# A change to a kernel

A Trainium2 kernel in raw Bass. Each change is traced through the code before it is run; then its result is given, and at the end why.

## The inputs

From the reference program:

~~~python
kernel_name = 'mk_flamingo_gated_d4_seqx_r8_97fbf6'
~~~

The reference program's inputs, by name, type and shape:

~~~text
x: float32 [2, 512, 128]
ctx_1024: float32 [2, 77, 128]
mask_1x1xSxS2_bk1: bool [1, 1, 512, 77]
mask_BxSx1_ik1: int32 [2, 512, 1]
g_xattn: float32 [4]
g_ffn: float32 [4]
L0_xattn_Wq: float32 [128, 128]
L0_xattn_Wk: float32 [128, 128]
L0_xattn_Wv: float32 [128, 128]
L0_xattn_Wp: float32 [128, 128]
L0_xattn_bp: float32 [128]
L0_xattn_lq1: float32 [4]
L0_xattn_lk1: float32 [4]
L0_xattn_lq2: float32 [4]
L0_xattn_lk2: float32 [4]
L0_xattn_subln_w: float32 [8]
L0_ffn_router_w: float32 [128, 8]
L0_ffn_w1: float32 [8, 128, 512]
L0_ffn_w2: float32 [8, 512, 128]
L1_xattn_Wq: float32 [128, 128]
L1_xattn_bq: float32 [128]
L1_xattn_Wk: float32 [128, 128]
L1_xattn_bk: float32 [128]
L1_xattn_Wv: float32 [128, 128]
L1_xattn_bv: float32 [128]
L1_xattn_Wo: float32 [128, 128]
L1_xattn_bo: float32 [128]
L1_ffn_W_r: float32 [128, 128]
L1_ffn_W_k: float32 [128, 128]
L1_ffn_W_v: float32 [128, 128]
L1_ffn_mu_r: float32 [128]
L1_ffn_mu_k: float32 [128]
L2_xattn_Wq: float32 [128, 128]
L2_xattn_bq: float32 [128]
L2_xattn_Wk: float32 [128, 128]
L2_xattn_bk: float32 [128]
L2_xattn_Wv: float32 [128, 128]
L2_xattn_bv: float32 [128]
L2_xattn_Wo: float32 [128, 128]
L2_xattn_bo: float32 [128]
L2_ffn_router_w: float32 [8, 128]
L2_ffn_router_bias: float32 [8]
L2_ffn_sw1: float32 [128, 256]
L2_ffn_sw3: float32 [128, 256]
L2_ffn_sw2: float32 [256, 128]
L2_ffn_ew1: float32 [8, 128, 128]
L2_ffn_ew2: float32 [8, 128, 128]
L3_xattn_Wq: float32 [128, 128]
L3_xattn_bq: float32 [128]
L3_xattn_Wk: float32 [128, 128]
L3_xattn_bk: float32 [128]
L3_xattn_Wv: float32 [128, 128]
L3_xattn_bv: float32 [128]
L3_xattn_Wo: float32 [128, 128]
L3_xattn_bo: float32 [128]
L3_ffn_mosa_router_w: float32 [128, 8]
L3_ffn_mosa_wqkv: float32 [128, 8, 192]
L3_ffn_mosa_wo: float32 [512, 128]
L3_ffn_dense_wqkv: float32 [128, 8, 192]
L3_ffn_dense_wo: float32 [512, 128]
~~~

## The kernel

This version passes the check below. Parts that the changes do not touch are left out, as marked.

~~~python
from contextlib import ExitStack
import numpy as np
import concourse.bass as bass
from concourse import mybir
F32 = mybir.dt.float32
I32 = mybir.dt.int32
U8 = mybir.dt.uint8
BF16 = mybir.dt.bfloat16
ALU = mybir.AluOpType
ACT = mybir.ActivationFunctionType
AX = mybir.AxisListType
D = 128
B = 2
T = 512
N = B * T
# ... lines 16 to 25 left out
ATTN = [dict(layer=0, nsub=4, nh=8, scale=0.5),
        dict(layer=2, nsub=2, nh=8, scale=8 ** -0.5),
        dict(layer=3, nsub=2, nh=4, scale=128 ** -0.5)]
# ... lines 29 to 45 left out
def centre_bank(i, b):
    return 5 if b and i in PREFETCHED else 2 * b
NHD = 8
HP = 64
# ... lines 50 to 94 left out
def signals(c):
    units = B * c["nsub"]
    parts = units * len(c["chunks"])
    own = len(DVE_CHUNKS[ATTN.index(c)])
    masked = c["layer"] == 2
    return dict(wide=1, keys=1, k_placed=1, values=B, v_placed=B, query=units, q_placed=units,
# ... lines 101 to 107 stand in the diff
    name = "by_dve" if j in own else "by_act"
    return name, before(a, name) + len(mine) * u + mine.index(j) + 1
POOL_SET = dict(mhalf=1, first=8, iota=9, ones=17, mbias=18, mask3=19, last=25)
def before(a, name):
    return sum(signals(c)[name] for c in ATTN[1:a])
# ... lines 113 to 123 left out
COLS = columns(("g", 8), ("lq1", 4), ("lk1", 4), ("lq2", 4), ("lk2", 4), ("subln", 1), ("bp", 1),
               ("bv2", 1), ("bv3", 1), ("bo1", 1), ("bo2", 1), ("bo3", 1), ("bq1", 1), ("mur", 1), ("muk", 1),
# ... lines 126 to 194 left out
def build(nc, A, out):
    with ExitStack() as ctx:
        sems = {}
        def S(name):
            if name not in sems:
                sems[name] = ctx.enter_context(nc.semaphore(name))
            return sems[name]
        def sb(name, shape, dt=F32):
            return ctx.enter_context(nc.sbuf_tensor(name, shape, dt))
        PS = ctx.enter_context(nc.psum_tensor("PS", [128, 8, 512], F32))
# ... lines 205 to 214 left out
        wf1 = sb("wf1", [128, 3, 128])
# ... lines 216 to 229 left out
        mask3f = sb("mask3", [128, N])
# ... lines 231 to 237 left out
        def V(name, p=128, j=None):
            lo, hi = COLS[name]
            return cols[0:p, lo:hi] if j is None else cols[0:p, lo + j:lo + j + 1]
# ... lines 241 to 244 left out
        sq = sb("sq", [128, B, T])
        xc = sb("xc", [128, B, T])
# ... lines 247 to 251 left out
        tg = sb("tg", [128, 8])
        small = sb("small", [128, 16])
# ... lines 254 to 270 left out
        PTB = sb("PTB", [128, 8, T])
# ... lines 272 to 275 left out
        OT = sb("OT", [128, B, 2, T])
# ... lines 277 to 285 left out
        yb = sb("yb", [128, B, T])
# ... lines 287 to 310 left out
        QK = [wmoe[:, r * 2 * T:(r + 1) * 2 * T].rearrange("p (j t) -> p j t", j=2) for r in range(2)]
        PR = [wmoe[:, (2 + r) * 2 * T:(3 + r) * 2 * T].rearrange("p (z t) -> p z t", z=2) for r in range(2)]
        PTR = [PTB[:, 2 * r:2 * r + 2] for r in range(2)]
        SW = [den[:, 2 * r:2 * r + 2] for r in range(2)]
# ... lines 315 to 340 left out
        xb = [x[:, b * T:(b + 1) * T] for b in range(B)]
# ... lines 342 to 356 left out
        lot = {name: n for n, group in enumerate(loads) for name, _ in group}
        @block.sync
        def _(sp):
            for n, group in enumerate(loads):
                if n == lot["wm"]:
                    sp.wait_ge(S("x_ready"), 2 * 6)
                if n == lot["ew1"]:
# ... lines 364 to 367 left out
                    sp.wait_ge(S("x_ready"), 2)
                for name, dst in group:
                    shape = dst.shape
# ... lines 371 to 383 left out
                    sp.dma_start(dst, src).then_inc(S(f"loaded_{n}"), 16)
# ... lines 385 to 397 left out
            for b in range(B):
                sp.wait_ge(S("x_ready"), 2 * 8 + b + 1 - 2)
# ... lines 400 to 412 left out
        def _(pe):
            def mm(o, l, r, start=True, stop=True):
                return nc.tensor.matmul(o, l, r, start=start, stop=stop, skip_group_check=True)
            def keep_clock(bank, *widths):
                for w in widths:
                    mm(PS[:, bank, 0:w], ident, cst[:, 0:w])
            def ln_centre(i, b):
                if i > 0:
                    pe.wait_ge(S("x_ready"), 2 * i + b - 1)
                else:
                    arrived(pe, *(("first", "x0") if b == 0 else ("x1",)))
                mm(PS[:, centre_bank(i, b), :], C("center"), xb[b]).then_inc(S("ln_centered"), 1)
            def ln_variance(i, b):
                pe.wait_ge(S("ln_act"), 2 * (2 * i + b) + 1)
                for t in range(TB):
                    last = mm(PS[:, spread_bank(i, b), t:t + 1], sq[:, b, t * 128:(t + 1) * 128], C("mean"))
                last.then_inc(S("ln_var"), 1)
            def ln_spread(i, b):
                pe.wait_ge(S("ln_rstd"), 2 * i + b + 1)
                for t in range(TB):
                    last = nc.tensor.transpose(PS[:, spread_bank(i, b), t * 128:(t + 1) * 128],
                                               rstd[:, b, t:t + 1].to_broadcast([128, 128]), ident)
# ... lines 435 to 444 stand in the diff
                nsub, chunks = c["nsub"], c["chunks"]
                s_ = lambda n: S("at_" + n)
                arrived(pe, f"wa{c['layer']}", "ctx8")
                pe.wait_ge(s_("wide"), a)
                for s in range(nsub):
                    last = mm(PS[:, KBANK[a], s * 154:s * 154 + 154], WIDE[a][:, 1, s * 128:(s + 1) * 128], ctxr[:, :, 0:SK])
                if vbias:
                    last = mm(PS[:, KBANK[a], 400:401], w[:, 3, :], V(vbias))
                last.then_inc(s_("keys"), 1)
                for b in range(B):
                    for j, (c0, m) in enumerate(chunks):
# ... lines 456 to 458 left out
            def attention0():
# ... lines 460 to 508 left out
                def project(b):
                    pe.wait_ge(S("l0_att_done"), b + 1)
                    mm(PS[:, 7, :], wa0[:, 3, :], att[:, b, :]).then_inc(S("l0_projected"), 1)
# ... lines 512 to 524 left out
                for part in (ln_variance, ln_spread):
                    if part is ln_spread:
                        arrived(pe, "const")
                        keep_clock(7, 512)
                    for b in range(B):
                        part(0, b)
                pe.wait_ge(S("ln_h"), 1)
                query(0, 7)
                pe.wait_ge(S("ln_h"), 2)
                query(1, 3)
                pe.wait_ge(S("ln_act"), 4)
# ... lines 536 to 547 left out
                for u in range(NU):
# ... lines 549 to 564 left out
                    elif u == 7:
                        project(0)
# ... lines 567 to 571 left out
                        pe.wait_ge(S("l0_o_placed"), u)
                    weigh(u, 0)
                    if u > 0:
# ... lines 575 to 581 stand in the diff
                pe.wait_ge(S("l0_taken"), NU - 1)
                turn_sums(NU - 1)
                ln_centre(1, 0)
                keep_clock(2, 512)
                ln_variance(1, 0)
                keep_clock(2, 512, 512)
                turn(1)
                ln_spread(1, 0)
# ... lines 590 to 596 stand in the diff
                chunks = c["chunks"]
                s_ = lambda n: S("at_" + n)
                layernorm(i)
                pe.wait_ge(s_("k_placed"), before(a, "k_placed") + 1)
                for b in range(B):
                    pe.wait_ge(S("ln_h"), 2 * i + b + 1)
                    if b == 1:
                        pe.wait_ge(s_("v_placed"), before(a, "v_placed") + 2)
                    for s in range(nsub):
                        mm(PS[:, 4 + 2 * b + s, :], WIDE[a][:, 0, s * 128:(s + 1) * 128], h[b]).then_inc(s_("query"), 1)
                units = [(b, s) for b in range(B) for s in range(nsub)]
                pe.wait_ge(S("pool_set"), POOL_SET["ones"])
                def scores(u, tiles):
                    b, s = units[u]
                    if s == 0 and tiles[0] == 0:
                        if a == 1:
                            pe.wait_ge(s_("k_built"), nsub * (b + 1))
                        pe.wait_ge(s_("q_placed"), before(a, "q_placed") + nsub * (b + 1))
# ... lines 615 to 619 left out
                    for t in tiles:
                        for g in range(4):
                            strip = slice(32 * g, 32 * g + 32)
                            last = mm(PS[:, g, (t - tiles[0]) * n:(t - tiles[0]) * n + n], QA[strip, nsub * b + s, t * 128:(t + 1) * 128],
                                      KA[a][strip, b, s, :])
                    last.then_inc(s_("scores"), 1)
                def turn_keys(u, *js):
                    if u == 0 and js[0] == 0:
                        pe.wait_ge(s_("q_placed"), before(a, "q_placed") + nsub * B)
                    for j in js:
                        if j >= 3:
# ... lines 631 to 637 stand in the diff
                    first = 3 if a == 1 else 2
                    done = before(a, "exps") + (TB if a == 1 else 2) * u
                    pe.wait_ge(s_("exps"), done + (3 if a == 1 else 1))
                    for j in js:
                        for t in range(first):
                            turned(j, t)
                    pe.wait_ge(s_("exps"), done + (4 if a == 1 else 2))
                    for j in js:
                        for t in range(first, TB):
                            last = turned(j, t)
                        last.then_inc(s_("turned_keys"), 1)
                def weigh(u, j):
                    b, s = units[u]
# ... lines 651 to 653 left out
                    if j == 0 and u > 0:
                        pe.wait_ge(s_("o_taken"), before(a, "o_taken") + u)
# ... lines 656 to 658 left out
                                  VA[a][0:m, b, s % 2, j, :], start=(j == 0 and t == 0), stop=(j == len(chunks) - 1))
                    if j == len(chunks) - 1:
                        last.then_inc(s_("weighed"), 1)
# ... lines 662 to 668 stand in the diff
                    last.then_inc(s_("turned"), 1)
                def project(b):
                    pe.wait_ge(s_("att_done"), before(a, "att_done") + b + 1)
                    mm(PS[:, 7, :], w[:, 3, :], att[:, b, :]).then_inc(s_("projected"), 1)
                def ending(b):
                    yield lambda: turn(b)
                    yield lambda: project(b)
                todo = []
                def step():
                    if todo:
                        todo.pop(0)()
                if a == 1:
                    scores(0, (0, 1))
                    scores(0, (2, 3))
                    keep_clock(4, 512, 512, 512, 512)
                else:
                    scores(0, range(TB))
                    keep_clock(4, 512, 512)
                for u in range(len(units)):
                    more = u + 1 < len(units)
# ... lines 689 to 706 left out
                    step()
                    if units[u][1] == nsub - 1:
                        todo += ending(units[u][0])
                    if units[u][0] == 1 and u + 1 < len(units):
                        step()
                ln_centre(i + 1, 0)
                step()
                ln_variance(i + 1, 0)
                step()
# ... lines 716 to 722 stand in the diff
                    if b == 0:
                        ln_centre(1, 1)
                    else:
                        ln_variance(1, 1)
                        keep_clock(2, 512)
                        ln_spread(1, 1)
                        keep_clock(2, 512)
                    pe.wait_ge(S("ln_h"), 2 + b + 1)
# ... lines 731 to 737 left out
                pe.wait_ge(S("at_k_placed"), 1)
                keep_clock(0, 512)
# ... lines 740 to 742 left out
                keep_clock(0, 512, 512)
                for t in range(NT):
                    pe.wait_ge(S("moe_G"), t + 1)
                    pe.wait_ge(S("moe_parts"), t // TB + 1)
                    for n, part in enumerate(hparts):
                        for k in range(2):
                            last = mm(PS[:, k, :], part[:, t * 128:(t + 1) * 128], GB[:, t % 2, k * 512:(k + 1) * 512],
# ... lines 750 to 753 left out
                pe.wait_ge(S("at_k_placed"), 2)
# ... lines 755 to 781 left out
                def combine(e):
                    pe.wait_ge(S("moe_GT"), e + 1)
                    for n, part in enumerate(eparts):
                        pe.wait_ge(S("moe_eo"), 3 * e + n + 1)
                        for k in range(2):
                            last = mm(PS[:, 2 + k, :], part[:, e % 2 * 128:e % 2 * 128 + 128], GB[:, e % 2, k * 512:(k + 1) * 512],
# ... lines 788 to 797 left out
            def linear():
                arrived(pe, "rows", "wa1")
                for b in range(B):
                    for j, bias in ((1, "bk1"), (2, "bv1")):
                        o = PS[0:SK, 4, (j - 1) * 256 + b * 128:(j - 1) * 256 + b * 128 + 128]
                        mm(o, ctxr[:, b, 0:SK], wa1[:, j, :], stop=False)
                        last = mm(o, C("ones", 1)[:, 0:SK], R(bias), start=False)
# ... lines 805 to 811 left out
                for b in range(B):
                    pe.wait_ge(S("ln_h"), 2 * 2 + b + 1)
# ... lines 814 to 820 left out
                for b in range(B):
                    pe.wait_ge(S("lin_rec"), b + 1)
                    for t in range(TB):
                        last = nc.tensor.transpose(PS[:, 2 * b + 1, t * 128:(t + 1) * 128],
                                                   xc[:, b, t * 128:(t + 1) * 128], ident)
                    last.then_inc(S("lin_bcast"), 1)
                for b in range(B):
                    pe.wait_ge(S("lin_att"), b + 1)
                    mm(PS[:, 6 + b, :], wa1[:, 3, :], att[:, b, :]).then_inc(S("lin_proj"), 1)
            def rwkv():
# ... lines 831 to 841 stand in the diff
                arrived(pe, "sw13", "sw2", "ew1", "ew2")
                def ups(n):
# ... lines 844 to 853 left out
                def downs(n):
                    j, b = divmod(n, 2)
                    if j < 2:
                        pe.wait_ge(S("ex_prod"), n + 1)
                        mm(PS[:, b, :], sw2[:, j, :], PTB[:, n, :], start=(j == 0), stop=False).then_inc(S("ex_down"), 1)
# ... lines 859 to 866 left out
                    for t in range(TB):
                        last = mm(PS[:, 4 + n % 4, t * 128:(t + 1) * 128], PTB[:, 4 + n % 4, t * 128:(t + 1) * 128],
# ... lines 869 to 875 left out
                pe.wait_ge(S("ln_h"), 2 * 5 + 1)
# ... lines 877 to 880 left out
                ln_spread(5, 1)
                pe.wait_ge(S("ln_h"), 2 * 5 + 2)
# ... lines 883 to 892 left out
            def final_layer():
# ... lines 894 to 931 left out
                def turn(n):
                    pe.wait_ge(S("d_exps"), 2 * tiles_done(n))
                    if n == 0:
                        pe.wait_ge(S("ln_h"), 2 * 7 + 2)
# ... lines 936 to 1038 left out
                def bank7_free(f):
# ... lines 1040 to 1046 left out
                    elif before7[1] == "y":
                        pe.wait_ge(S("x_ready"), 2 * 7 + 1)
# ... lines 1049 to 1061 left out
                keep_clock(3, 512, 512)
                pe.wait_ge(S("ln_h"), 2 * 7 + 1)
# ... lines 1064 to 1072 left out
                keep_clock(3, 512, 512)
                pe.wait_ge(S("d_swap"), 4)
                scores(0)
                ln_spread(7, 1)
                pe.wait_ge(S("d_v_placed"), 2)
                values(2, 6)
                pe.wait_ge(S("ln_h"), 2 * 7 + 2)
# ... lines 1080 to 1083 left out
                for n in range(NS):
# ... lines 1085 to 1088 left out
                    if n == 1:
                        keep_clock(6, 512)
# ... lines 1091 to 1116 left out
        def _(act):
            A_ = nc.scalar.activation
            def ln_squares(i, b):
                act.wait_ge(S("ln_centered"), 2 * i + b + 1)
                A_(sq[:, b, :], PS[:, centre_bank(i, b), :], ACT.Square).then_inc(S("ln_act"), 1)
                nc.scalar.copy(xc[:, b, :], PS[:, centre_bank(i, b), :]).then_inc(S("ln_act"), 1)
# ... lines 1123 to 1125 left out
            def bias(name, s):
                at = COLS[name][0] - COLS["bq2"][0] + s
                return padded[:, at:at + 1]
            def context(a, kbias, kfunc, obias):
                nsub = ATTN[a]["nsub"]
                s_ = lambda n: S("at_" + n)
                act.wait_ge(s_("keys"), before(a, "keys") + 1)
                act.wait_ge(S("bias_padded"), 16 * 4)
                A_(small[:, 11 + a:12 + a], PS[:, KBANK[a], 400:401], ACT.Identity, bias=V(obias))
                for s in range(nsub):
                    src = PS[:, KBANK[a], s * 154:s * 154 + 154]
# ... lines 1137 to 1142 stand in the diff
                s_ = lambda n: S("at_" + n)
                layernorm(i)
                for b in range(B):
                    for s in range(nsub):
                        act.wait_ge(s_("query"), before(a, "query") + nsub * b + s + 1)
                        A_(QA[:, nsub * b + s, :], PS[:, 4 + 2 * b + s, :], ACT.Identity,
# ... lines 1149 to 1162 stand in the diff
                    A_(tile, tile, ACT.Exp, scale=c["scale"]).then_inc(s_("exps"), 1)
                def half_weights(u, half):
                    act.wait_ge(s_("diffs"), 2 * u + half + 1)
                    tiles = WQS[u % 2][:, 2 * half:2 * half + 2, 0:c["rows"]]
                    A_(tiles, tiles, ACT.Exp, scale=c["scale"]).then_inc(s_("exps"), 1)
                def copy(u, j):
                    m = chunks[j][1]
                    act.wait_ge(s_("turned_keys"), before(a, "turned_keys") + u * len(chunks) + j + 1)
# ... lines 1171 to 1177 left out
                for u, (b, s) in enumerate(units):
                    more = u + 1 < len(units)
# ... lines 1180 to 1189 left out
                    else:
                        for j in range(len(chunks)):
                            copy(u, j)
# ... lines 1193 to 1207 stand in the diff
                    nc.scalar.copy(QA0[:, u, :], PS[0:WIDE0, bank, :]).then_inc(S("l0_q_placed"), 1)
                def weights(u, c):
                    for g in range(NG):
                        m = chunk0(g, c)[1]
                        act.wait_ge(S("l0_turned_scores"), 6 * u + 3 * c + g + 1)
                        A_(P0[3 * c + g][0:m, :], PS[0:m, 3 + g, :], ACT.Exp, scale=0.5).then_inc(S("l0_exps"), 1)
# ... lines 1214 to 1222 stand in the diff
                def sums(u):
                    act.wait_ge(S("l0_weighed"), u + 1)
                    nc.scalar.copy(oT, PS[0:WIDE0, 6, :]).then_inc(S("l0_o_placed"), 1)
                for u in range(4 * B):
# ... lines 1227 to 1229 left out
                    if u > 0:
                        sums(u - 1)
# ... lines 1232 to 1243 stand in the diff
                    act.wait_ge(S("moe_logits"), b + 1)
                    nc.scalar.copy(hparts[0][:, b * T:(b + 1) * T], PS[:, 4 + b, :])
                    nc.scalar.copy(left_h[b], PS[:, 4 + b, :]).then_inc(S("moe_htok"), 1)
                act.wait_ge(S("moe_choice"), 1)
                A_(rt[:, 2, :], rt[:, 1, :], ACT.Exp).then_inc(S("moe_exp"), 1)
                context(1, "bk2", ACT.Identity, "bo2")
# ... lines 1250 to 1256 left out
                for e in range(E):
                    act.wait_ge(S("moe_up"), e + 1)
                    if e >= 2:
                        act.wait_ge(S("moe_down"), e - 1)
                    A_(hid[:, e % 2, :], PS[:, 4 + e % 2, :], ACT.Gelu_apprx_tanh).then_inc(S("moe_gelu"), 1)
# ... lines 1262 to 1284 stand in the diff
                A_(rt[:, 0, :], PS[:, 6, 0:64], ACT.Sigmoid).then_inc(S("ex_sig"), 1)
                for n in range(20):
# ... lines 1287 to 1291 left out
                    A_(PTB[:, 4 + n % 4, :], PS[:, 2 + n % 2, :],
                       ACT.Silu if n < 4 else ACT.Gelu).then_inc(S("ex_act"), 1)
            def final_layer():
                def pair(r):
# ... lines 1296 to 1298 left out
                    for j in range(2):
                        act.wait_ge(S("d_pair"), 2 * r + j + 1)
                        A_(QK[r % 2][:, j, :], PS[:, at + j, :], ACT.Copy,
                           scale=(HP ** -0.5, 1.0)[j]).then_inc(S("d_raw"), 1)
# ... lines 1303 to 1311 left out
                def exps(n):
# ... lines 1313 to 1319 left out
                    for k, t in enumerate(TURNS[i]):
                        for z in range(2):
                            A_(PR[n % 2][:, z, to:to + (t + 1) * 128],
                               PS[:, ring_banks("turn", n).start + z, to:to + (t + 1) * 128], ACT.Exp,
                               bias=mxd[:, n % 2, k, z:z + 1],
                               accum_out=dend[:, r % 2, t, z:z + 1]).then_inc(S("d_exps"), 1)
                        to += (t + 1) * 128
                def turned(n):
# ... lines 1328 to 1336 left out
                def sparse(b, s):
# ... lines 1338 to 1345 left out
                    elif s == "slots":
                        act.wait_ge(S("sp_taken"), made(b, s))
                        A_(sps[:, 0, :], slot[:, 8:16], ACT.Exp, scale=-1.0).then_inc(S("sp_exps"), 1)
                    elif s == "scores":
                        act.wait_ge(S("sp_diff"), 1)
                        A_(spp, sdiff, ACT.Exp, scale=HP ** -0.5).then_inc(S("sp_exps"), 1)
                def filler(f):
                    if f is None or f[0] == "spread":
# ... lines 1354 to 1375 left out
                for n in range(NS):
# ... lines 1377 to 1381 left out
                    turned(n)
# ... lines 1383 to 1389 left out
                        pair(n // 3 + 2)
                act.wait_ge(S("d_spread"), PAIRS)
# ... lines 1392 to 1397 stand in the diff
            moe()
            linear()
# ... lines 1400 to 1405 left out
        def _(dve):
# ... lines 1407 to 1411 left out
            def ln_scale(i, b):
                k = 2 * i + b + 1
                dve.wait_ge(S("ln_bcast"), k)
                dve.wait_ge(S("ln_act"), 2 * k)
                v.tensor_tensor(h[b], xc[:, b, :], PS[:, spread_bank(i, b), :], ALU.mult).then_inc(S("ln_h"), 1)
            def layernorm(i):
                for part in (ln_eps, ln_scale):
                    for b in range(B):
                        part(i, b)
            def widen(dst, src, width):
# ... lines 1422 to 1429 stand in the diff
                nh, chunks = c["nh"], c["chunks"]
                s_ = lambda n: S("at_" + n)
                vm = C("vmask8" if nh == 8 else "vmask16").rearrange("p (c f) -> p c f", f=64)
                full = [j for j, (_, m) in enumerate(chunks) if m == 128]
                for b in range(B):
                    dve.wait_ge(s_("values"), before(a, "values") + b + 1)
# ... lines 1436 to 1445 left out
            def attention(a, i, layer):
                c = ATTN[a]
                nsub, nh = c["nsub"], c["nh"]
# ... lines 1449 to 1451 left out
                units = [(b, s) for b in range(B) for s in range(nsub)]
# ... lines 1453 to 1466 left out
                def differences(u):
                    m = mx[:].rearrange("p z n -> p (z n)").rearrange("p (g t) -> p g t", t=TB)
                    src = PS[:, 0:4, 0:TB * SK].rearrange("p g (t k) -> p g t k", k=SK)
                    dve.wait_ge(s_("scores"), before(a, "scores") + u + 1)
                    link(v.tensor_reduce(m, src, AX.X, ALU.max))
                    if u > 1:
                        dve.wait_ge(s_("turned_keys"), before(a, "turned_keys") + len(chunks) * (u - 1))
# ... lines 1474 to 1479 left out
                def take(u):
                    b, s = units[u]
                    dve.wait_ge(s_("weighed"), before(a, "weighed") + u + 1)
# ... lines 1483 to 1487 left out
                    dst = OT[:, b, 0, :].rearrange("p (t f) -> p t f", t=TB)[:, :, 64 * z:64 * z + 64]
                    v.tensor_tensor(heads(dst), heads(o[:, :, 0:64]), share, ALU.mult).then_inc(s_("o_taken"), 1)
                def place(b):
# ... lines 1491 to 1500 stand in the diff
                        todo.pop(0)()
                def copy(u, j):
                    m = chunks[j][1]
                    dve.wait_ge(s_("turned_keys"), before(a, "turned_keys") + u * len(chunks) + j + 1)
# ... lines 1505 to 1510 left out
                for u, (b, s) in enumerate(units):
                    more = u + 1 < len(units)
# ... lines 1513 to 1521 left out
                    step()
                    take(u)
                    if s == nsub - 1:
                        todo += [lambda b=b: place(b), lambda b=b: add(b)]
                    if b == 1 and u + 1 < len(units):
                        step()
                step()
                ln_eps(i + 1, 0)
                step()
                ln_scale(i + 1, 0)
                while todo:
                    step()
            def attention0():
# ... lines 1535 to 1568 left out
                def take(u):
# ... lines 1570 to 1578 left out
                    dst = ot0[:, b, :, 64 * z:64 * z + 72]
                    if s < 2:
                        v.tensor_tensor(heads(dst), sums, share, ALU.mult).then_inc(S("l0_taken"), 1)
                    else:
                        second = OT[:, b, 1, 0:TB * 72].rearrange("p (t f) -> p t f", t=TB)
                        link(v.tensor_tensor(heads(second), sums, share, ALU.mult))
                        v.scalar_tensor_tensor(dst, second, small[:, 4:5], dst, ALU.mult, ALU.add).then_inc(S("l0_taken"), 1)
# ... lines 1586 to 1593 left out
                def scale(b):
# ... lines 1595 to 1597 left out
                                    ALU.mult).then_inc(S("l0_rms_done"), 1)
                def place(b):
# ... lines 1600 to 1607 stand in the diff
                    ln_eps(0, b)
                keys(1)
                for b in range(B):
# ... lines 1611 to 1618 left out
                for u in range(NU):
                    if u + 1 < NU:
                        maxima(u + 1, 1)
                    if u == 7:
                        place(0)
                    if u + 1 < NU:
                        add_max(u + 1)
                    if u + 2 < NU:
                        maxima(u + 2, 0)
                    if u > 0:
                        take(u - 1)
                    if u == 5:
                        mean_squares(0)
                    elif u == 6:
                        scale(0)
                    elif u == 7:
                        add(0)
                take(NU - 1)
                mean_squares(1)
                ln_eps(1, 0)
                scale(1)
                ln_scale(1, 0)
                place(1)
# ... lines 1642 to 1650 left out
            def moe():
# ... lines 1652 to 1700 left out
                for e in range(E):
# ... lines 1702 to 1706 left out
                    hi, mid, lo = (part[:, e % 2 * 128:e % 2 * 128 + 128] for part in eparts)
# ... lines 1708 to 1715 left out
                for b in range(B):
                    link(v.tensor_tensor(yb[:, b, :], gateb[:, b * T:(b + 1) * T], PS[:, 2 + b, :], ALU.mult))
                    residual(b, 4)
            def linear():
# ... lines 1720 to 1730 left out
                for b in range(B):
                    dve.wait_ge(S("lin_q"), b + 1)
                    link(v.tensor_scalar(qf[:, b, :], PS[:, 6 + b, :], V("bq1"), 8 ** -0.5, ALU.add, ALU.mult))
                    v.tensor_scalar(qf[:, b, :], qf[:, b, :], 0.0, 1e-6, ALU.max, ALU.add).then_inc(S("lin_qf"), 1)
                for b in range(B):
# ... lines 1736 to 1738 left out
                    widen(xc[:, b, :], rmsr[:, b, :, :], 8).then_inc(S("lin_rec"), 1)
                for b in range(B):
                    dve.wait_ge(S("lin_bcast"), b + 1)
# ... lines 1742 to 1762 stand in the diff
                ln_eps(5, 1)
                ln_scale(5, 1)
                def routing():
                    dve.wait_ge(S("ex_sig"), 1)
                    link(v.tensor_tensor(rt[:, 1, :], rt[:, 0, :], V("rbias"), ALU.add))
# ... lines 1768 to 1783 left out
                for n in range(4):
# ... lines 1785 to 1788 left out
                    v.tensor_tensor(PTB[:, n, :], PTB[:, 4 + n, :], PS[:, 4 + n % 2, :],
                                    ALU.mult).then_inc(S("ex_prod"), 1)
                dve.wait_ge(S("ex_comb"), 1)
                for n in range(4, 20):
# ... lines 1793 to 1796 left out
                    for t in range(TB):
                        at = (b * TB + t) * 8 + e
                        part, total = PS[:, 4 + n % 4, t * 128:(t + 1) * 128], htok[:, b * TB + t, :]
                        if e == 0:
                            last = v.tensor_scalar(total, part, rt[:, 9, at:at + 1], None, ALU.mult)
                        else:
                            last = v.scalar_tensor_tensor(total, part, rt[:, 9, at:at + 1], total, ALU.mult, ALU.add)
                    last.then_inc(S("ex_summed"), 1)
                for b in range(B):
                    dve.wait_ge(S("ex_whole"), b + 1)
                    v.scalar_tensor_tensor(xb[b], PS[:, b, :], tg[:, 6:7], xb[b], ALU.mult,
                                           ALU.add).then_inc(S("x_ready"), 1)
            def final_layer():
                v.memset(wk, 0.0).then_inc(S("sp_marks"), 1)
                def maxima(n):
# ... lines 1812 to 1823 left out
                    for k, t in enumerate(TURNS[i]):
# ... lines 1825 to 1874 left out
                def sparse(b, s):
# ... lines 1876 to 1924 left out
                    elif s == "y":
                        dve.wait_ge(S("last_y"), b + 1)
                        v.scalar_tensor_tensor(xb[b], PS[:, 7 if b == 0 else ring_banks("turn", NS - 2).start, :], tg[:, 7:8], xb[b], ALU.mult,
                                               ALU.add).then_inc(S("x_ready"), 1)
# ... lines 1929 to 1967 left out
            for n in range(2):
                to = wqk0[:, n].rearrange("p (s g r) -> p s g r", s=4, g=NG)
                of = wa0[:, n].rearrange("p (s r) -> p s r", s=4)
                v.tensor_copy(to[:, :, 0:2, 0:12], of[:, :, 0:24].rearrange("p s (g r) -> p s g r", g=2)).then_inc(S("l0_widened"), 1)
                v.tensor_copy(to[:, :, 2, 0:8], of[:, :, 24:32]).then_inc(S("l0_widened"), 1)
            arrived(dve, "cols", "first")
            link(v.tensor_tensor(small[:, 8:12], V("lq1"), V("lk1"), ALU.mult))
            v.tensor_reduce(small[:, 0:1], small[:, 8:12], AX.X, ALU.add).then_inc(S("lam_dots"), 1)
            dve.wait_ge(S("lam_dots"), 1)
            link(v.tensor_tensor(small[:, 8:12], V("lq2"), V("lk2"), ALU.mult))
            v.tensor_reduce(small[:, 1:2], small[:, 8:12], AX.X, ALU.add).then_inc(S("lam_dots"), 1)
            dve.wait_ge(S("gates"), 2)
# ... lines 1980 to 1982 left out
            link(v.tensor_scalar(small[:, 6:7], V("mur"), -1.0, 1.0, ALU.mult, ALU.add))
            link(v.tensor_scalar(small[:, 7:8], V("muk"), -1.0, 1.0, ALU.mult, ALU.add))
            dve.wait_ge(S("gates"), 2)
# ... lines 1986 to 1996 left out
        def _(pool):
# ... lines 1998 to 2009 left out
            def build(b):
                if b == 0:
                    pool.wait_ge(S("at_k_placed"), 1)
# ... lines 2013 to 2023 left out
            def final_layer():
                layernorm(7)
                def first_keys():
                    keys_, turned = QK[0][:, 1, :], SW[0][:, 1, :]
# ... lines 2028 to 2031 left out
                    g.tensor_tensor(keys_, keys_, turned, ALU.add).then_inc(S("d_roped"), 1)
                def rope(r):
                    qk, turned = QK[r % 2], SW[r % 2]
                    table = lambda name: C3(name).unsqueeze(1).to_broadcast([128, 2, T])
                    pool.wait_ge(S(f"d_moved_{r % 2}"), 64 * ((r + r % 2) // 2))
                    g.tensor_tensor(turned, turned, table("ropes"), ALU.mult).then_inc(S("d_roped"), 1)
                    g.tensor_tensor(qk, qk, table("ropec"), ALU.mult).then_inc(S("d_roped"), 1)
                    pool.wait_ge(S("d_roped"), 3 * r + 1)
                    g.tensor_tensor(qk, qk, turned, ALU.add).then_inc(S("d_roped"), 1)
                pool.wait_ge(S("pool_set"), POOL_SET["last"])
                first_keys()
                def sparse_rope():
                    turned = trig[:, 2:4]
# ... lines 2045 to 2047 left out
                    g.tensor_tensor(turned, turned, table(1), ALU.mult).then_inc(S("sp_roped"), 1)
                    g.tensor_tensor(sqk, sqk, table(0), ALU.mult).then_inc(S("sp_roped"), 1)
                    pool.wait_ge(S("sp_roped"), 2)
                    g.tensor_tensor(sqk, sqk, turned, ALU.add).then_inc(S("sp_roped"), 1)
# ... lines 2052 to 2076 left out
            pool.wait_ge(S("x_ready"), 2)
# ... lines 2078 to 2085 left out
            g.tensor_copy(mask3f[:], mask3).then_inc(S("pool_set"), 1)
            layernorm(2)
            layernorm(3)
            pool.wait_ge(S("x_ready"), 2 * 4)
# ... lines 2090 to 2169 left out
~~~

## The check

Each version is built for the chip and then run in the instruction-level simulator with its race detector on. The run must end, and the outputs must be finite and agree with the reference within bounds. A version can fail by a data race, a semaphore race, a deadlock, NaN or inf, wrong values, a read of memory that it has not written, or a refusal by the build. The simulator fills memory that was never written with NaN and refuses most reads of bytes that still belong to an earlier tile.

## Change 1, to the kernel above

~~~diff
--- before.py
+++ after.py
@@ -101,7 +101,7 @@
                 k_built=units, scores=units * (2 if masked else 1), left=units * TB,
                 max_taken=units * TB, pool_diffs=units * TB, exps=units * (TB if masked else 2),
                 turned_keys=parts, by_dve=units * own, by_act=parts - units * own,
-                weighed=units, o_taken=units, turned=B, att_done=B, projected=B, y_placed=B)
+                weighed=units, o_taken=units, turned=B, att_done=B, projected=B)
 def copied(a, u, j):
     own, all_ = DVE_CHUNKS[a], range(len(ATTN[a]["chunks"]))
     mine = [k for k in all_ if (k in own) == (j in own)]
@@ -435,10 +435,10 @@
                 last.then_inc(S("ln_bcast"), 1)
             def layernorm(i):
                 for part in (ln_centre, ln_variance, ln_spread):
-                    if part is ln_spread:
-                        pe.wait_ge(S("ln_act"), 4 * i + 2)
-                        keep_clock(centre_bank(i, 0), 512, 256)
                     for b in range(B):
+                        if part is ln_spread and b == 1:
+                            pe.wait_ge(S("ln_act"), 4 * i + 2)
+                            keep_clock(centre_bank(i, 0), 256)
                         part(i, b)
             def context(a, w, vbias):
                 c = ATTN[a]
@@ -575,7 +575,7 @@
                         if u + 1 < NU:
                             pe.wait_ge(S("l0_added"), u + 2)
                         else:
-                            pe.wait_ge(S("l0_y_placed"), 1)
+                            pe.wait_ge(S("x_ready"), 1)
                         turn_sums(u - 1)
                 weigh(NU - 1, 1)
                 keep_clock(2, 512)
@@ -590,7 +590,7 @@
                 keep_clock(2, 512)
                 project(1)
                 keep_clock(2, 512, 512)
-                pe.wait_ge(S("l0_y_placed"), B)
+                pe.wait_ge(S("x_ready"), B)
             def attention(a, i, w):
                 c = ATTN[a]
                 nsub, nh = c["nsub"], c["nh"]
@@ -631,7 +631,7 @@
                             name, count = copied(a, u, j - 2)
                             pe.wait_ge(s_(name), count)
                         elif j == 2 and u == 3:
-                            pe.wait_ge(s_("y_placed"), before(a, "y_placed") + 1)
+                            pe.wait_ge(S("x_ready"), 2 * i + 1)
                     turned = lambda j, t: nc.tensor.transpose(
                         PS[0:chunks[j][1], TURNED_BANK[a][j], t * 128:(t + 1) * 128],
                         WQS[u % 2][:, t, chunks[j][0]:chunks[j][0] + chunks[j][1]], ident)
@@ -662,7 +662,7 @@
                 def turn(b):
                     pe.wait_ge(s_("o_taken"), before(a, "o_taken") + nsub * (b + 1))
                     if b == 1:
-                        pe.wait_ge(s_("y_placed"), before(a, "y_placed") + 1)
+                        pe.wait_ge(S("x_ready"), 2 * i + 1)
                     for t in range(TB):
                         last = nc.tensor.transpose(PS[:, 7, t * 128:(t + 1) * 128], OT[:, b, 0, t * 128:(t + 1) * 128],
                                                    ident)
@@ -716,7 +716,7 @@
                 ln_spread(i + 1, 0)
                 while todo:
                     step()
-                pe.wait_ge(s_("y_placed"), before(a, "y_placed") + B)
+                pe.wait_ge(S("x_ready"), 2 * i + 2)
             def moe():
                 arrived(pe, "rw0")
                 for b in range(B):
@@ -831,11 +831,11 @@
                 layernorm(3)
                 arrived(pe, "wf1")
                 for b in range(B):
-                    pe.wait_ge(S("mix_in"), 2 * b + 1)
+                    pe.wait_ge(S("mix_in"), b + 1)
+                    mm(PS[:, 5 + 2 * b, :], wf1[:, 1, :], sq[:, b, :]).then_inc(S("mix_up"), 1)
+                for b in range(B):
+                    pe.wait_ge(S("mix_in"), B + b + 1)
                     mm(PS[:, 4 + 2 * b, :], wf1[:, 0, :], xc[:, b, :]).then_inc(S("mix_up"), 1)
-                    pe.wait_ge(S("mix_in"), 2 * b + 2)
-                    mm(PS[:, 5 + 2 * b, :], wf1[:, 1, :], sq[:, b, :]).then_inc(S("mix_up"), 1)
-                for b in range(B):
                     pe.wait_ge(S("mix_k2"), b + 1)
                     mm(PS[:, 2 * b, :], wf1[:, 2, :], att[:, b, :]).then_inc(S("mix_v"), 1)
             def experts():
@@ -1137,6 +1137,9 @@
                     dst = (kT if a == 1 else KA3)[:, s, :]
                     last = A_(dst, src, kfunc, bias=bias(kbias, s))
                 last.then_inc(s_("k_placed"), 1)
+            def biased(b, column, made_, done):
+                act.wait_ge(S("bias_scaled"), made_)
+                A_(xb[b], xb[b], ACT.Identity, bias=small[:, column:column + 1]).then_inc(S(done), 1)
             def attention(a, i, qbias):
                 c = ATTN[a]
                 nsub = c["nsub"]
@@ -1149,14 +1152,6 @@
                            bias=bias(qbias, s)).then_inc(s_("q_placed"), 1)
                 units = [(b, s) for b in range(B) for s in range(nsub)]
                 chunks = c["chunks"]
-                def project(b):
-                    act.wait_ge(s_("projected"), before(a, "projected") + b + 1)
-                    A_(yb[:, b, :], PS[:, 7, :], ACT.Identity, bias=small[:, 11 + a:12 + a]).then_inc(s_("y_placed"), 1)
-                todo = []
-                def step():
-                    if todo:
-                        todo.pop(0)()
-                nothing = lambda: None
                 def weights(u, t):
                     act.wait_ge(s_("pool_diffs"), TB * u + t + 1)
                     tile = WQS[u % 2][:, t, :]
@@ -1193,15 +1188,9 @@
                         if more:
                             for half in range(2):
                                 half_weights(u + 1, half)
-                    step()
-                    if s == nsub - 1:
-                        todo += [nothing]
-                        todo += [lambda b=b: project(b)]
-                    if b == 1 and u + 1 < len(units):
-                        step()
+                    if a == 1 and u < B:
+                        biased(u, 10, 3, "at_biased")
                 ln_squares(i + 1, 0)
-                while todo:
-                    step()
             def attention0():
                 def place(u, bank):
                     act.wait_ge(S("l0_query"), u + 1)
@@ -1214,9 +1203,6 @@
                 def root(b):
                     act.wait_ge(S("l0_rms_eps"), b + 1)
                     A_(rmsr[:, b, :, :], rms[:, b, :].rearrange("p (t n) -> p t n", t=TB), ACT.Sqrt).then_inc(S("l0_rms_r"), 1)
-                def project(b):
-                    act.wait_ge(S("l0_projected"), b + 1)
-                    A_(yb[:, b, :], PS[:, 7, :], ACT.Identity, bias=V("bp")).then_inc(S("l0_y_placed"), 1)
                 layernorm(0)
                 for u, bank in enumerate((7, 3, 6, 7, 6)):
                     place(u, bank)
@@ -1232,12 +1218,11 @@
                     weights(u, 1)
                     if u == 6:
                         root(0)
-                    elif u == 7:
-                        project(0)
+                    elif 2 <= u < 4:
+                        biased(u - 2, 14, 1, "l0_biased")
                 sums(4 * B - 1)
                 ln_squares(1, 0)
                 root(1)
-                project(1)
             def moe():
                 ln_squares(1, 1)
                 for b in range(B):
@@ -1262,23 +1247,25 @@
             def linear():
                 layernorm(2)
                 for b in range(B):
+                    biased(b, 15, 2, "lin_biased")
+                act.wait_ge(S("at_k_placed"), 1)
+                A_(small[:, 10:11], small[:, 12:13], ACT.Identity, scale=tg[:, 2:3]).then_inc(S("bias_scaled"), 1)
+                for b in range(B):
                     act.wait_ge(S("lin_num"), b + 1)
                     nc.scalar.copy(yb[:, b, :], PS[:, 2 * b, :]).then_inc(S("lin_numc"), 1)
-                for b in range(B):
-                    act.wait_ge(S("lin_proj"), b + 1)
-                    act.wait_ge(S("lin_att"), b + 1)
-                    A_(yb[:, b, :], PS[:, 6 + b, :], ACT.Identity, bias=V("bo1")).then_inc(S("lin_y"), 1)
             def rwkv():
                 layernorm(3)
-                for b in range(B):
-                    act.wait_ge(S("ln_h"), 2 * 3 + b + 1)
-                    for mu, dst in ((0, xc), (1, sq)):
+                A_(small[:, 8:9], small[:, 6:7], ACT.Sigmoid)
+                for mu, dst in ((1, sq), (0, xc)):
+                    for b in range(B):
+                        act.wait_ge(S("ln_h"), 2 * 3 + b + 1)
                         A_(dst[:, b, :], hp[:, b, 0:T], ACT.Identity, scale=small[:, 6 + mu:7 + mu]).then_inc(S("mix_previous"), 1)
                 for b in range(B):
-                    act.wait_ge(S("mix_up"), 2 * b + 1)
+                    act.wait_ge(S("mix_up"), b + 1)
+                    A_(PTB[:, b, :], PS[:, 5 + 2 * b, :], ACT.Relu).then_inc(S("mix_act"), 1)
+                for b in range(B):
+                    act.wait_ge(S("mix_up"), B + b + 1)
                     A_(yb[:, b, :], PS[:, 4 + 2 * b, :], ACT.Sigmoid).then_inc(S("mix_act"), 1)
-                    act.wait_ge(S("mix_up"), 2 * b + 2)
-                    A_(PTB[:, b, :], PS[:, 5 + 2 * b, :], ACT.Relu).then_inc(S("mix_act"), 1)
             def experts():
                 ln_squares(5, 1)
                 act.wait_ge(S("ex_logits"), 1)
@@ -1392,6 +1379,9 @@
                 nc.scalar.copy(sdiff, PS[:, 7, :]).then_inc(S("d_taken"), 1)
             arrived(act, "cols")
             A_(tg[:], V("g"), ACT.Tanh).then_inc(S("gates"), 1)
+            act.wait_ge(S("gates"), 1)
+            for n, name in enumerate(("bp", "bo1")):
+                A_(small[:, 14 + n:15 + n], V(name), ACT.Identity, scale=tg[:, n:n + 1]).then_inc(S("bias_scaled"), 1)
             act.wait_ge(S("lam_dots"), 2)
             A_(small[:, 2:4], small[:, 0:2], ACT.Exp).then_inc(S("gates"), 1)
             attention0()
@@ -1422,8 +1412,8 @@
                 n = src.shape[2]
                 return v.tensor_copy(dst.rearrange("p (t n w) -> p t n w", t=TB, n=n),
                                      src.unsqueeze(3).to_broadcast([128, TB, n, width]))
-            def residual(b, gate):
-                v.scalar_tensor_tensor(xb[b], yb[:, b, :], tg[:, gate:gate + 1], xb[b], ALU.mult,
+            def residual(b, gate, of=None):
+                v.scalar_tensor_tensor(xb[b], yb[:, b, :] if of is None else of, tg[:, gate:gate + 1], xb[b], ALU.mult,
                                        ALU.add).then_inc(S("x_ready"), 1)
             def context(a):
                 c = ATTN[a]
@@ -1491,10 +1481,14 @@
                     dve.wait_ge(s_("turned"), before(a, "turned") + b + 1)
                     v.tensor_copy(att[:, b, :], PS[:, 7, :]).then_inc(s_("att_done"), 1)
                 def add(b):
-                    dve.wait_ge(s_("y_placed"), before(a, "y_placed") + b + 1)
+                    dve.wait_ge(s_("projected"), before(a, "projected") + b + 1)
                     if a == 2:
-                        link(v.tensor_tensor(yb[:, b, :], yb[:, b, :], mask3f[:, b * T:(b + 1) * T], ALU.mult))
-                    residual(b, layer)
+                        link(v.scalar_tensor_tensor(yb[:, b, :], PS[:, 7, :], small[:, 13:14], mask3f[:, b * T:(b + 1) * T],
+                                                    ALU.add, ALU.mult))
+                        residual(b, layer)
+                    else:
+                        dve.wait_ge(S("at_biased"), b + 1)
+                        residual(b, layer, PS[:, 7, :])
                 todo = []
                 def step():
                     if todo:
@@ -1600,8 +1594,9 @@
                     dve.wait_ge(S("l0_turned"), b + 1)
                     v.tensor_scalar(att[:, b, :], PS[:, 7, :], small[:, 5:6], None, ALU.mult).then_inc(S("l0_att_done"), 1)
                 def add(b):
-                    dve.wait_ge(S("l0_y_placed"), b + 1)
-                    residual(b, 0)
+                    dve.wait_ge(S("l0_projected"), b + 1)
+                    dve.wait_ge(S("l0_biased"), b + 1)
+                    residual(b, 0, PS[:, 7, :])
                 dve.wait_ge(S("l0_keys"), 1)
                 keys(0)
                 for b in range(B):
@@ -1742,21 +1737,29 @@
                     dve.wait_ge(S("lin_numc"), b + 1)
                     v.tensor_tensor(att[:, b, :], yb[:, b, :], PS[:, 2 * b + 1, :], ALU.mult).then_inc(S("lin_att"), 1)
                 for b in range(B):
-                    dve.wait_ge(S("lin_y"), b + 1)
-                    residual(b, 1)
+                    dve.wait_ge(S("lin_proj"), b + 1)
+                    dve.wait_ge(S("lin_biased"), b + 1)
+                    residual(b, 1, PS[:, 6 + b, :])
             def rwkv():
                 layernorm(3)
-                for b in range(B):
+                def mixed(mu, b):
+                    dst = (xc, sq)[mu]
                     dve.wait_ge(S("ln_h"), 2 * 3 + b + 1)
-                    for mu, dst in ((0, xc), (1, sq)):
-                        dve.wait_ge(S("mix_previous"), 2 * b + mu + 1)
-                        v.scalar_tensor_tensor(dst[:, b, :], h[b], V("mur" if mu == 0 else "muk"), dst[:, b, :],
-                                               ALU.mult, ALU.add).then_inc(S("mix_in"), 1)
-                for b in range(B):
-                    dve.wait_ge(S("mix_act"), 2 * b + 2)
+                    dve.wait_ge(S("mix_previous"), B * (1 - mu) + b + 1)
+                    v.scalar_tensor_tensor(dst[:, b, :], h[b], V("mur" if mu == 0 else "muk"), dst[:, b, :],
+                                           ALU.mult, ALU.add).then_inc(S("mix_in"), 1)
+                def squared(b):
+                    dve.wait_ge(S("mix_act"), b + 1)
                     v.tensor_tensor(att[:, b, :], PTB[:, b, :], PTB[:, b, :], ALU.mult).then_inc(S("mix_k2"), 1)
+                mixed(1, 0)
+                mixed(1, 1)
+                mixed(0, 0)
+                squared(0)
+                mixed(0, 1)
+                squared(1)
                 for b in range(B):
                     dve.wait_ge(S("mix_v"), b + 1)
+                    dve.wait_ge(S("mix_act"), B + b + 1)
                     link(v.tensor_tensor(yb[:, b, :], yb[:, b, :], PS[:, 2 * b, :], ALU.mult))
                     residual(b, 5)
             def experts():
~~~

### Trace

1. The diff, hunk by hunk.
- `signals`: the name `y_placed` goes.
- PE `layernorm`: `keep_clock` on `centre_bank(i, 0)` moves between the two `ln_spread` calls, one matmul of 256 columns.
- PE `attention0`, twice: waits on `l0_y_placed` become waits on `x_ready` (1, then B).
- PE `attention`, three places: `y_placed` becomes `x_ready` 2i+1, 2i+1 and 2i+2.
- PE `rwkv`: up matmuls are reordered, banks 5, 7, then 4, 6; `mix_in` counts change.
- ACT: new `biased` writes `xb[b]` in place; the `project` functions and the `lin_y` evacuation go; `small` columns 8, 10, 14, 15 are written; new semaphores are `bias_scaled`, `l0_biased`, `lin_biased`, `at_biased`.
- DVE: `residual` may read PSUM directly (bank 7, or 6+b); the `add` functions wait on `projected`; `rwkv` is reordered.

2. `layernorm` on PE. The keep-alive matmul writes bank `centre_bank(i, 0)`, which is bank 0, after `ln_act` 4i+2. For b=0 the `ln_act` values 4i+1 and 4i+2 are the square and the copy out of that bank, so both ACT readers have finished. The wait closes this.

3. Scaled biases. `gates` is 1 after the tanh and ACT waits for it before reading `tg`. `bias_scaled` then counts 1 (column 14, `bp`), 2 (column 15, `bo1`) and 3 (column 10, in `linear`). All three increments are on ACT, and the waits ask 1, 2 and 3 for the matching columns. Column 10 was DVE scratch through `small[:, 8:12]`; ACT waits `lam_dots` 2 early, after the last reduce of that scratch. Column 12 is written by `context(1, ...)` ahead of `at_k_placed`, and ACT waits `at_k_placed` 1 before reading it. The algebra holds: x + g·bias + g·P equals x + g·(P + bias).

4. Is `xb[b]` overwritten while PE still reads it? In `attention0`, `biased(u - 2, 14, 1, "l0_biased")` runs at u=2 and 3, after ACT's `layernorm(0)`, whose `ln_squares` waited `ln_centered` 1 and 2. Those are the matmuls that read `xb`. The next reader, `ln_centre(1, b)`, waits `x_ready` 1+b, and DVE's residual waits `l0_biased` b+1. No unordered pair shows here.

5. The new operands. `residual(b, 0, PS[:, 7, :])` gives VectorE one tensor from PSUM and one from SBUF; the Trainium skill's PSUM page allows at most one PSUM tensor input, so it is legal. With a == 2, `PS[:, 7, :]`, pointer scalar `small[:, 13:14]` and `mask3f` likewise have one PSUM tensor.

6. The first replaced PE wait in `attention0`. NU is 8: ACT loops `range(4 * B)` and PE calls `project(0)` at u == 7. In PE's last trip, u=7, the order is `project(0)`, `weigh(7, 0)`, then, since u+1 < NU is false, `pe.wait_ge(S("x_ready"), 1)`, and only then `turn_sums(6)`. Who raises `x_ready` to 1? The printed increments are `residual`, the end of `experts` and the final layer's "y". In layer 0 only `add(0)` can do it.

7. Where is `add(0)` on DVE? Its loop at u=7 reads: `place(0)`, then, under `if u > 0`, `take(u - 1)`, which is `take(6)`, and after that `elif u == 7: add(0)`. So `x_ready` 1 comes after `take(6)` on DVE, whose queue is strict FIFO. The diff alters the body of `add` but leaves this loop alone.

8. Does `take(6)` need `turn_sums(6)`? Its wait stands in lines 1570 to 1578, which are left out. The printed parts: ACT's `sums(u)` copies bank 6 into `oT`, a `WIDE0`-row array with tokens along the free axis. `take(u)` multiplies `sums` by `share` into `dst` of `ot0[:, b, :, ...]`, or, for s of 2 and more as in `take(6)`, into `second` and from there into `dst`, with tokens on partitions. The step between can only be the transposition in `turn_sums(u)`. After the loop, PE waits `l0_taken` NU-1 = 7 before `turn_sums(7)`, so take number 7, `take(6)`, must free what `turn_sums(6)` filled. Hence `take(6)` consumes `turn_sums(6)` and has to wait for it.

9. The cycle then is: PE at u=7 holds `turn_sums(6)` until `x_ready` is 1; `x_ready` 1 is issued by DVE's `add(0)`; `add(0)` stands behind `take(6)`; `take(6)` waits on `turn_sums(6)`. Could an earlier trip break it? At u=1 and u=4 PE takes the other branch, `l0_added` 3 and 6, which DVE's `add_max(u+1)` gives before `take(u-1)`, so those trips run. In the old code ACT's `project(0)` gave `l0_y_placed` 1 after `l0_projected`, independent of DVE's `take(6)`. With that evacuation removed, the release of bank 7 moved behind `take(6)`. Nothing printed opens the ring.

10. The remaining places. The second `attention0` wait, `x_ready` B, follows `project(1)` at the end and adds no ring in the printed lines. In `attention` with a=1, DVE queues `place(0)` and `add(0)` after u=1; at u=2 `place(0)` steps before `take(2)` and `add(0)` after it. PE's waits for 2i+1 in `turn_keys` at u=3 depend on lines 689 to 706, which are left out.

11. `rwkv` counts. ACT raises `mix_previous` 1, 2 for mu=1 and 3, 4 for mu=0; DVE waits B(1-mu)+b+1, that is 1, 2, 3, 4. `mix_in` 1, 2 release banks 5 and 7, and 3, 4 release banks 4 and 6. Relu raises `mix_act` to 1, 2 and sigmoid to 3, 4, against waits b+1 and B+b+1. `squared(0)` follows `mixed(0, 0)`, and PE's `mix_k2` wait follows the matmul of `mix_in` 3, so no ring forms. `linear` waits `lin_proj` b+1 and `lin_biased` b+1 before reading bank 6+b, which closes its reads.

12. Weighing: the bias algebra, counters and operands hold. The ring of steps 6 to 9 lies in the first layer and exists on every schedule, because both queues are fixed in order. Its one unseen link is the wait inside `take`, which the data flow requires. The forecast is a hang in `attention0` at u=7, before any output is written.

Verdict before the run: it deadlocks (chance of passing: 7 in 100).

### Result

The version deadlocked.

~~~text
DeadlockException: Deadlock detected!
simulate(): machine quiescent with 23 timeline(s) still parked — deadlock:
  core 0 I-2878: parked on SemWait { wait: SyncWait { sync_type: semaphore, id: 142, ant_name: Some("l0_weighed"), wait_mode: sem_ge_imm, wait_value: Some(8), wait_reg: None }, receive_overhead_ns: 8 }
  core 0 I-3652: parked on SemWait { wait: SyncWait { sync_type: semaphore, id: 145, ant_name: Some("l0_turned_sums"), wait_mode: sem_ge_imm, wait_value: Some(7), wait_reg: None }, receive_overhead_ns: 7 }
[cut]
~~~

## Trying a fix

Steps 6 to 9 found this fault. The wait for `l0_turned_sums` 7 is by its number DVE's `take(6)`; that for `l0_weighed` 8 is ACT's `sums(7)`, starved because PE has not reached `weigh(NU - 1, 1)`. The message is cut before PE's line. `add(0)` must precede `take(6)`.

~~~diff
--- before.py
+++ after.py
@@ -1617,4 +1617,5 @@
                     if u == 7:
                         place(0)
+                        add(0)
                     if u + 1 < NU:
                         add_max(u + 1)
@@ -1627,6 +1628,4 @@
                     elif u == 6:
                         scale(0)
-                    elif u == 7:
-                        add(0)
                 take(NU - 1)
                 mean_squares(1)
~~~

At u=7, `add(0)` needs `l0_projected` 1 and `l0_biased` 1. PE issues `project(0)` after `place(0)` and before its `x_ready` wait; ACT issued `biased` at u=2. So `x_ready` reaches 1 before `take(6)`, the ring opens, and bank 7 stays guarded against its reader. No count changes. The remaining risk is a second fault that this early stop hid: the in-place bias of `xb[b]`, the later attention layers, or the reordered `rwkv`. Chance of passing: 82 in 100.

The patched version passed the check.

The run confirms that with `add(0)` ahead of `take(6)` the program ends with outputs within bounds; the patched version was not run on a chip. The patch cures the fault. It adds no order beyond the one that the waits already ask for, since `turn_sums(6)`, which `take(6)` needs, waits for `x_ready` 1 anyway. That `add(0)` must precede `take(6)` holds as long as PE waits for `x_ready` 1 ahead of `turn_sums(6)`.

## Why change 1 failed

The rule is from the code, with strict FIFO queues for VectorE from the Trainium skill's PSUM page: a wait must not need work that is queued behind the work it holds up.

Before the change, ACT's `project(0)` evacuated bank 7 and raised `l0_y_placed` without needing `take(6)`. A chip would hang too, since both queues and both waits are the same there; not run.

The trace in hindsight. Steps 6 to 9 decided it, and they hold. Step 8 inferred the wait in `take` from data flow because its lines are left out; the printed message agrees with it. Step 10 left the later attention waits open, on left-out lines; the patched version keeps them and passed, which settles them for the simulator only. The trace named no second fault, and the run showed none.

To carry over. When a wait is pointed at another increment, as when a PSUM evacuation moves to another engine, check whether the step that gives the increment stands in its engine's queue behind work that needs what the wait holds up.
